# A change to a kernel

A Trainium2 kernel in raw Bass. Each change is traced through the code before it is run; then its result is given, and at the end why.

## The inputs

From the reference program:

~~~python
kernel_name = 'mk_pixart_resid_d1_seqx_r4_71a25c'
~~~

The reference program's inputs, by name, type and shape:

~~~text
x: float32 [4, 512, 512]
ctx_2048: float32 [4, 512, 512]
itok_B_779_1933: int32 [4]
L0_ffn_gate_w: float32 [8, 512]
L0_ffn_w1: float32 [8, 512, 352]
L0_ffn_w2: float32 [8, 352, 512]
L0_ffn_w3: float32 [8, 512, 352]
L0_ffn_sw1: float32 [512, 352]
L0_ffn_sw2: float32 [352, 512]
L0_ffn_sw3: float32 [512, 352]
~~~

## The kernel

This version passes the check below. Parts that the changes do not touch are left out, as marked.

~~~python
from contextlib import ExitStack
import numpy as np
import concourse.bass as bass
from concourse import mybir
ALU = mybir.AluOpType
ACT = mybir.ActivationFunctionType
AX = mybir.AxisListType
F32 = mybir.dt.float32
F32R = mybir.dt.float32r
BF16 = mybir.dt.bfloat16
I32 = mybir.dt.int32
U32 = mybir.dt.uint32
P = 128
EPS = 1e-5
HEADS = 8
DH = 64
SCALE = 1.0 / (DH ** 0.5 * float(np.log(20)))
def part_sum(part):
    return 32 if part == 2 else 16
def load_part(sp, weights, part, w, landed):
    f = weights["f"][part]
    if part < 2:
        sp.dma_start(f[:, :, :], w.rearrange("(c p) h -> p c h", p=P)).then_inc(landed, 16)
        return
    m = f.shape[1] - 1
    rows = w.shape[0]
    sp.dma_start(f[:, 0:m, :], w[0:m * P].rearrange("(m p) n -> p m n", p=P)).then_inc(landed, 16)
    sp.dma_start(f[0:rows - m * P, m, :], w[m * P:rows]).then_inc(landed, 16)
def split_high(nc, weights, part, p, made):
    f, hi = weights["f"][part], weights["hi"][p][part]
    if part < 2:
        nc.scalar.activation(hi[:, :, :], f[:, :, :], ACT.Copy).then_inc(made, 1)
        return
    m, r = f.shape[1] - 1, weights["last_rows"]
    nc.scalar.activation(hi[:, 0:m, :], f[:, 0:m, :], ACT.Copy).then_inc(made, 1)
    nc.scalar.activation(hi[0:r, m, :], f[0:r, m, :], ACT.Copy).then_inc(made, 1)
def split_low(nc, weights, part, p, made):
    f, hi, lo = weights["f"][part], weights["hi"][p][part], weights["lo"][p][part]
    if part < 2:
        nc.vector.tensor_tensor(lo[:, :, :], f[:, :, :], hi[:, :, :].bitcast(F32), ALU.subtract).then_inc(made, 1)
        return
    m, r = f.shape[1] - 1, weights["last_rows"]
    nc.vector.tensor_tensor(lo[:, 0:m, :], f[:, 0:m, :], hi[:, 0:m, :].bitcast(F32), ALU.subtract).then_inc(made, 1)
    nc.vector.tensor_tensor(lo[0:r, m, :], f[0:r, m, :], hi[0:r, m, :].bitcast(F32), ALU.subtract).then_inc(made, 1)
def attention_block(nc, ctx, dims, dram, keep):
    B, C, L = dims["B"], dims["C"], dims["L"]
    NH = B * HEADS
    NT = B * C // P
    KC = L // P
    def sb(name, shape, dt=F32):
        return ctx.enter_context(nc.sbuf_tensor(name, shape, dt))
    def sem(name):
        return ctx.enter_context(nc.semaphore(name))
    x1, xt = keep["x1"], keep["xt"]
    ident, ones_f = keep["ident"], keep["ones_f"]
    gate_t, logits_t, weights = keep["gate_t"], keep["logits_t"], keep["weights"]
    E, H = dims["E"], dims["H"]
    xd = [sb(f"xd{p}", [P, L]) for p in range(2)]
    kd = [sb(f"kd{p}", [P, L]) for p in range(2)]
    k_rows = [sb(f"k_rows{p}", [P, 4, P]) for p in range(2)]
    q_f = sb("q_f", [DH, L])
    q_hi = [sb(f"q_hi{p}", [P, L], F32R) for p in range(2)]
    q_lo = [sb(f"q_lo{p}", [P, L], F32R) for p in range(2)]
    k_hl = [sb(f"k_hl{p}", [P, L], F32R) for p in range(2)]
    k_h1 = [sb(f"k_h1{p}", [P, L], F32R) for p in range(2)]
    v_t = [sb(f"v_t{p}", [P, KC, 3, DH]) for p in range(2)]
    probs = [sb(f"probs{p}", [P, KC, L]) for p in range(2)]
    diag = sb("diag", [P, KC, P], F32R)
    numer = sb("numer", [P, L])
    sums_t = sb("sums_t", [P, L])
    recip_col = sb("recip_col", [P, L // 32])
    recip = sb("recip", [P, L])
    attn = sb("attn", [P, L])
    x_hat = [sb(f"x_hat{p}", [P, L]) for p in range(2)]
    gate_sb = sb("gate_sb", [E, L])
    neg_ident = sb("neg_ident", [P, P])
    ones_r = sb("ones_r", [P, P], F32R)
    zeros_f = sb("zeros_f", [P, L])
    stats = [sb(f"stats{p}", [P, 6]) for p in range(2)]
    mv = [sb(f"mv{p}", [P, 2]) for p in range(2)]
    rstd = [sb(f"rstd{p}", [P, 2]) for p in range(2)]
    var_e = sb("var_e", [P, 1])
    minus_half = sb("minus_half", [P, 1])
    stats2 = sb("stats2", [P, 6])
    mv2 = sb("mv2", [P, 2])
    rstd2 = sb("rstd2", [P, 2])
    qmax = [sb(f"qmax{p}", [P, KC]) for p in range(2)]
    len_i = sb("len_i", [P, B], I32)
    len_f = sb("len_f", [P, B])
    len_ln = sb("len_ln", [P, B])
    s_pair = sb("s_pair", [P, NH // 2])
    ps_max = ctx.enter_context(nc.psum_tensor("ps_max", [P, 2, L], F32))
    ps_s = ctx.enter_context(nc.psum_tensor("ps_s", [P, KC, L], F32))
    ps_o = ctx.enter_context(nc.psum_tensor("ps_o", [P, L], F32))
    ps_t = ctx.enter_context(nc.psum_tensor("ps_t", [P, KC, P], F32))
    len_landed = sem("len_landed")
    x1_landed = sem("x1_landed")
    x_landed = [sem(f"x_landed{p}") for p in range(2)]
    k_landed = [sem(f"k_landed{p}") for p in range(2)]
    rows_landed = [sem(f"k_rows_landed{p}") for p in range(2)]
    pad_stored = sem("pad_stored")
    ident_zero = sem("ident_zero")
    ident_made = sem("ident_made")
    consts_made = sem("consts_made")
    len_cast = sem("len_cast")
    len_logged = sem("len_logged")
    scale_made = sem("scale_made")
    stats_raw = sem("stats_raw")
    stats_made = sem("stats_made")
    rstd_step = sem("rstd_step")
    rstd_made = sem("rstd_made")
    qhi_made = sem("qhi_made")
    khi_made = sem("khi_made")
    kh1_made = sem("kh1_made")
    qf_made = sem("qf_made")
    qlo_made = sem("qlo_made")
    klo_made = sem("klo_made")
    max_ready = sem("max_ready")
    max_taken = sem("max_taken")
    diag_made = sem("diag_made")
    row_ready = sem("row_ready")
    row_made = sem("row_made")
    v_made = sem("v_made")
    s_ready = sem("s_ready")
    exp_done = sem("exp_done")
    pv_done = sem("pv_done")
    numer_made = sem("numer_made")
    sums_turned = sem("sums_turned")
    recip_made = sem("recip_made")
    attn_made = sem("attn_made")
    x1_made = sem("x1_made")
    stats2_raw = sem("stats2_raw")
    stats2_made = sem("stats2_made")
    rstd2_made = sem("rstd2_made")
    xhat_made = sem("xhat_made")
    xhat_stored = sem("xhat_stored")
    xt_ready = sem("xt_ready")
    xt_made = sem("xt_made")
    gate_landed = sem("gate_landed")
    gate_turned = sem("gate_turned")
    gate_made = sem("gate_made")
    logits_ready = sem("logits_ready")
    logits_made = sem("logits_made")
    w_landed = [sem(f"shared_w{n}_landed") for n in (1, 3, 2)]
    whi_made = sem("shared_whi_made")
    wlo_made = sem("shared_wlo_made")
    pool_passed, act_passed, dve_passed, sp_passed = (sem(f"{e}_passed") for e in ("pool", "act", "dve", "sp"))
    x_rows = dram["x"].rearrange("b (h d) l -> (b h) d l", d=DH)
    c_rows = dram["ctx"].rearrange("b (h d) l -> (b h) d l", d=DH)
    xn_rows = dram["xn"]
    k_pairs = dram["ctx"].rearrange("b (i g j) (a f) -> (b i) a j g f", g=4, j=32, a=4)
    head_rows = [slice(0, DH), slice(DH, P)]
    def within(i, p, ahead=0):
        return not isinstance(i, int) or 0 <= 2 * i + p + ahead < NH
    block = ctx.enter_context(nc.Block("attention"))
    @block.sync
    def _(sp):
        def load(i, b):
            for p in range(2):
                if not isinstance(i, int) or i >= 1:
                    heads = 2 * i + (p - 1)
                    if not isinstance(i, int):
                        heads = sp.snap(heads)
                    sp.wait_ge(klo_made, heads)
                    sp.wait_ge(kh1_made, heads)
                    sp.wait_ge(qlo_made, heads)
                    sp.sem_inc(sp_passed, 1)
                for half in head_rows:
                    sp.dma_start(xd[p][half, :], x_rows[2 * i + p]).then_inc(x_landed[p], 16)
                for half in head_rows:
                    sp.dma_start(kd[p][half, :], c_rows[2 * i + p]).then_inc(k_landed[p], 16)
            if not isinstance(i, int) or i >= 2:
                pairs = i - 1 if isinstance(i, int) else sp.snap(i - 1)
                sp.wait_ge(v_made, pairs)
                sp.sem_inc(sp_passed, 1)
            for a in range(4):
                sp.dma_start(k_rows[b][a * 32:(a + 1) * 32, :, :], k_pairs[i, a]).then_inc(rows_landed[b], 16)
        def store(t, b):
            sp.wait_ge(xhat_made, t + 1)
            sp.dma_start(xn_rows[bass.ts(t, P), :], x_hat[b][:, :]).then_inc(xhat_stored, 16)
        load(0, 0)
        sp.dma_start(len_i[:, :], dram["lengths"].partition_broadcast(P)).then_inc(len_landed, 16)
        sp.dma_start(gate_sb[:, :], dram["gate"]).then_inc(gate_landed, 16)
        load(1, 1)
        sp.dma_start(x1[:, :, :], dram["x"].rearrange("b (t p) l -> p (b t) l", p=P)).then_inc(x1_landed, 16)
        sp.wait_ge(consts_made, 1)
        sp.dma_start(xn_rows[NT * P:NT * P + P, :], zeros_f[:, :]).then_inc(pad_stored, 16)
        sp.dma_start(dram["out"][NT * P:NT * P + P, :], zeros_f[:, :]).then_inc(pad_stored, 16)
        load(2, 0)
        load(3, 1)
        for n, w in enumerate((dram["sw1"], dram["sw3"], dram["sw2"])):
            load_part(sp, weights, n, w, w_landed[n])
        with sp.Fori(0, (NT - 4) // 2) as k:
            for b in range(2):
                load(k * 2 + (4 + b), b)
                store(k * 2 + b, b)
        for t in range(NT - 4, NT):
            store(t, t % 2)
        sp.wait_ge(xhat_stored, 16 * NT)
        sp.wait_ge(pad_stored, 32)
    @block.gpsimd
    def _(pool):
        nc.gpsimd.memset(ident[:, :], 0.0).then_inc(ident_zero, 1)
        pool.wait_ge(ident_zero, 1)
        nc.gpsimd.affine_select(out=ident[:, :], in_=ident[:, :], compare_op=ALU.not_equal, fill=1.0, base=0,
                                pattern=[[-1, P]], channel_multiplier=1).then_inc(ident_made, 1)
        nc.gpsimd.memset(minus_half[:, :], -0.5).then_inc(ident_zero, 1)
        pool.wait_ge(ident_zero, 2)
        def inverse_sigma(made, count, mean_var, out):
            nc.gpsimd.tensor_scalar(var_e[:, :], mean_var[:, 1:2], EPS, None, ALU.add).then_inc(rstd_step, 1)
            pool.wait_ge(rstd_step, count * 2 + 1)
            nc.gpsimd.tensor_tensor(out[:, 0:1], var_e[:, :], minus_half[:, :], ALU.pow).then_inc(rstd_step, 1)
            pool.wait_ge(rstd_step, count * 2 + 2)
            pool.sem_inc(pool_passed, 1)
            nc.gpsimd.tensor_scalar(out[:, 1:2], mean_var[:, 0:1], out[:, 0:1], -1.0, ALU.mult,
                                    ALU.mult).then_inc(made, 1)
        def queries(i, p, calls):
            pool.wait_ge(stats_made, 2 * i + p + 1)
            pool.sem_inc(pool_passed, 1)
            inverse_sigma(rstd_made, calls, mv[p], rstd[p])
            pool.wait_ge(rstd_made, 2 * i + p + 1)
            pool.sem_inc(pool_passed, 1)
            nc.gpsimd.tensor_scalar(q_f[:, :], xd[p][0:DH, :], rstd[p][0:DH, 0:1], rstd[p][0:DH, 1:2], ALU.mult,
                                    ALU.add).then_inc(qf_made, 1)
            pool.wait_ge(qhi_made, 2 * i + p + 1)
            pool.wait_ge(qf_made, 2 * i + p + 1)
            nc.gpsimd.tensor_tensor(q_lo[p][0:DH, :], q_f[:, :], q_hi[p][0:DH, :].bitcast(F32),
                                    ALU.subtract).then_inc(qlo_made, 1)
            pool.wait_ge(qlo_made, 2 * i + p + 1)
            pool.sem_inc(pool_passed, 1)
        def add_attention(i):
            pool.wait_ge(attn_made, i + 1)
            nc.gpsimd.tensor_tensor(x1[:, i, :], x1[:, i, :], attn[:, :], ALU.add).then_inc(x1_made, 1)
            pool.wait_ge(x1_made, i + 1)
            pool.sem_inc(pool_passed, 1)
        def tile_sigma(t, calls):
            pool.wait_ge(stats2_made, t + 1)
            pool.sem_inc(pool_passed, 1)
            inverse_sigma(rstd2_made, calls, mv2, rstd2)
        for n in range(3):
            queries(n // 2, n % 2, n)
        pool.wait_ge(x1_landed, 16)
        def pair(i, calls):
            later = within(i, 0, 3)
            if later:
                queries(i + 1, 1, calls)
            if not isinstance(i, int) or i >= 1:
                add_attention(i - 1)
            if within(i, 0, 4):
                queries(i + 2, 0, calls + 1)
            if not isinstance(i, int) or i >= 1:
                tile_sigma(i - 1, calls + 2 if within(i, 0, 4) else calls + 1 if later else calls)
        pair(0, 3)
        with pool.Fori(1, NT - 2) as i:
            pair(i, i * 3 + 2)
        calls = (NT - 2) * 3 + 2
        pair(NT - 2, calls)
        pair(NT - 1, calls + 2)
        add_attention(NT - 1)
        tile_sigma(NT - 1, calls + 3)
    @block.scalar
    def _(act):
        def highs(i, p):
            act.wait_ge(k_landed[p], 32 * (i + 1))
            if not isinstance(i, int) or i >= 1:
                act.wait_ge(s_ready, 2 * (2 * i + p - 1))
            nc.scalar.activation(k_hl[p][:, :], kd[p][:, :], ACT.Copy).then_inc(khi_made, 1)
            act.wait_ge(rstd_made, 2 * i + p + 1)
            act.wait_ge(x_landed[p], 32 * (i + 1))
            nc.scalar.activation(q_hi[p][:, :], xd[p][:, :], ACT.Identity, scale=rstd[p][:, 0:1],
                                 bias=rstd[p][:, 1:2]).then_inc(qhi_made, 1)
            nc.scalar.activation(k_h1[p][0:DH, :], kd[p][0:DH, :], ACT.Copy).then_inc(kh1_made, 1)
        def max_row(i, p):
            act.wait_ge(row_ready, 2 * i + p + 1)
            nc.scalar.activation(q_lo[p][DH:DH + 1, :], ps_max[DH:DH + 1, 0, :], ACT.Copy).then_inc(row_made, 1)
        def exponents(i, p):
            if not isinstance(i, int) or i >= 1:
                act.wait_ge(pv_done, 2 * i + p - 1)
            for half in range(2):
                c = slice(half * KC // 2, (half + 1) * KC // 2)
                act.wait_ge(s_ready, 2 * (2 * i + p) + half + 1)
                act.sem_inc(act_passed, 1)
                nc.scalar.activation(probs[p][:, c, :], ps_s[:, c, :], ACT.Exp,
                                     scale=s_pair[:, bass.ts(i, 1)]).then_inc(exp_done, 1)
        def numerators(i, p):
            act.wait_ge(pv_done, 2 * i + p + 1)
            if not isinstance(i, int) or i >= 1:
                act.wait_ge(attn_made, i)
            rows = head_rows[p]
            nc.scalar.activation(numer[rows, :], ps_o[rows, :], ACT.Copy).then_inc(numer_made, 1)
        def tile_high(t):
            act.wait_ge(xt_ready, t + 1)
            nc.scalar.activation(xt[:, :, bass.ts(t, P)], ps_t[:, :, :], ACT.Copy).then_inc(xt_made, 1)
        def step(i, p, b):
            if within(i, p, -1):
                numerators(*((i - 1, 1) if p == 0 else (i, 0)))
            if within(i, p, 1):
                exponents(*((i, 1) if p == 0 else (i + 1, 0)))
            if p and (not isinstance(i, int) or i >= 2):
                tile_high(i - 2)
            if within(i, p, 3):
                highs(*((i + 1, 1) if p == 0 else (i + 2, 0)))
            if within(i, p, 2):
                max_row(i + 1, p)
        def weights_high(part):
            act.wait_ge(w_landed[part], part_sum(part))
            split_high(nc, weights, part, 0, whi_made)
        act.wait_ge(consts_made, 1)
        highs(0, 0)
        act.wait_ge(len_cast, 1)
        nc.scalar.activation(len_ln[:, :], len_f[:, :], ACT.Ln).then_inc(len_logged, 1)
        highs(0, 1)
        act.wait_ge(gate_turned, 1)
        nc.scalar.activation(gate_t[:, :, :], ps_t[:, :, 0:E], ACT.Copy).then_inc(gate_made, 1)
        max_row(0, 0)
        act.wait_ge(scale_made, 1)
        exponents(0, 0)
        highs(1, 0)
        max_row(0, 1)
        for i in range(4):
            step(i, 0, i % 2)
            step(i, 1, i % 2)
        with act.Fori(0, (NT - 6) // 2) as k:
            for b in range(2):
                step(k * 2 + (4 + b), 0, b)
                step(k * 2 + (4 + b), 1, b)
        step(NT - 2, 0, 0)
        step(NT - 2, 1, 0)
        weights_high(0)
        step(NT - 1, 0, 1)
        weights_high(1)
        step(NT - 1, 1, 1)
        weights_high(2)
        numerators(NT - 1, 1)
        tile_high(NT - 2)
        for q in range(dims["early_logits"]):
            act.wait_ge(logits_ready, q + 1)
            nc.scalar.activation(logits_t[:, bass.ts(q, L)], ps_max[0:E, q % 2, :], ACT.Copy).then_inc(logits_made, 1)
        tile_high(NT - 1)
    @block.vector
    def _(dve):
        nc.vector.memset(zeros_f[:, :], 0.0).then_inc(consts_made, 1)
        nc.vector.memset(ones_f[:, :], 1.0)
        for b in range(2):
            last = nc.vector.memset(v_t[b][:, :, 1, :], 1.0)
        last.then_inc(consts_made, 1)
        dve.wait_ge(consts_made, 2)
        nc.vector.tensor_copy(ones_r[:, :], ones_f[:, :])
        for p in range(2):
            nc.vector.tensor_copy(q_lo[p][DH:96, :], zeros_f[DH:96, :])
            nc.vector.tensor_copy(k_h1[p][DH:96, :], zeros_f[DH:96, :]).then_inc(consts_made, 1)
        dve.wait_ge(consts_made, 4)
        for p in range(2):
            nc.vector.tensor_scalar(k_h1[p][DH:DH + 1, :], zeros_f[DH:DH + 1, :], 1.0, None,
                                    ALU.add).then_inc(consts_made, 1)
        dve.wait_ge(ident_made, 1)
        nc.vector.tensor_scalar(neg_ident[:, :], ident[:, :], -1.0, None, ALU.mult).then_inc(consts_made, 1)
        def head_stats(i, p):
            dve.wait_ge(x_landed[p], 32 * (i + 1))
            nc.vector.bn_stats(stats[p][:, :], xd[p][:, :]).then_inc(stats_raw, 1)
            if not isinstance(i, int) or i >= 1:
                dve.wait_ge(rstd_made, 2 * i + p - 1)
            dve.wait_ge(stats_raw, 2 * i + p + 1)
            dve.sem_inc(dve_passed, 1)
            nc.vector.bn_aggr(mv[p][:, :], stats[p][:, :]).then_inc(stats_made, 1)
        def key_low(i, p):
            dve.wait_ge(khi_made, 2 * i + p + 1)
            nc.vector.tensor_tensor(k_hl[p][DH:P, :], kd[p][DH:P, :], k_hl[p][DH:P, :].bitcast(F32),
                                    ALU.subtract).then_inc(klo_made, 1)
        def values(i, b, turns):
            dve.wait_ge(rows_landed[b], 64 * (turns + 1))
            if not isinstance(i, int) or i >= 2:
                dve.wait_ge(pv_done, 2 * i - 2)
            for p in range(2):
                last = nc.vector.transpose(v_t[b][:, :, 2 * p, :].rearrange("p c (g j) -> p g c j", g=2),
                                           k_rows[b][:, 2 * p:2 * p + 2, :].rearrange("p g (j c) -> p g c j", c=KC))
            last.then_inc(v_made, 1)
        def take_max(i, p, half):
            dve.wait_ge(max_ready, 2 * (2 * i + p) + half + 1)
            nc.vector.tensor_reduce(qmax[p][:, 2 * half:2 * half + 2], ps_max[:, :, :], AX.X,
                                    ALU.max).then_inc(max_taken, 1)
        def spread_max(i, p):
            dve.wait_ge(max_taken, 2 * (2 * i + p) + 2)
            if not isinstance(i, int) or i >= 1 or p:
                dve.wait_ge(row_ready, 2 * i + p)
            nc.vector.tensor_tensor(diag[:, :, :], neg_ident[:, :].unsqueeze(1).to_broadcast([P, KC, P]),
                                    qmax[p][:, :].unsqueeze(2).to_broadcast([P, KC, P]),
                                    ALU.mult).then_inc(diag_made, 1)
        def turn_sums(i, p):
            dve.wait_ge(pv_done, 2 * i + p + 1)
            if not isinstance(i, int) or i >= 1:
                dve.wait_ge(recip_made, 2 * i - 1)
            nc.vector.transpose(sums_t[head_rows[p], :], ps_o[head_rows[1 - p], :]).then_inc(sums_turned, 1)
        def normalize(i):
            dve.wait_ge(sums_turned, 2 * i + 2)
            nc.vector.reciprocal(recip_col[:, :],
                                 sums_t[:, :].rearrange("p (b c) -> p b c", c=32)[:, :, 0]).then_inc(recip_made, 1)
            dve.wait_ge(recip_made, 2 * i + 1)
            nc.vector.transpose(recip[:, :],
                                recip_col[:, :].unsqueeze(2).to_broadcast([P, L // 32, 32])).then_inc(recip_made, 1)
            dve.wait_ge(recip_made, 2 * i + 2)
            dve.wait_ge(numer_made, 2 * i + 2)
            if not isinstance(i, int) or i >= 1:
                dve.wait_ge(x1_made, i)
            nc.vector.tensor_tensor(attn[:, :], numer[:, :], recip[:, :], ALU.mult).then_inc(attn_made, 1)
        def tile_stats(t):
            dve.wait_ge(x1_made, t + 1)
            nc.vector.bn_stats(stats2[:, :], x1[:, t, :]).then_inc(stats2_raw, 1)
            dve.wait_ge(stats2_raw, t + 1)
            dve.sem_inc(dve_passed, 1)
            nc.vector.bn_aggr(mv2[:, :], stats2[:, :]).then_inc(stats2_made, 1)
        def tile_norm(t, b):
            dve.wait_ge(rstd2_made, t + 1)
            if not isinstance(t, int) or t >= 1:
                dve.wait_ge(xhat_stored, 16 * t)
            if not isinstance(t, int) or t >= 2:
                dve.wait_ge(xt_ready, t - 1)
            nc.vector.tensor_scalar(x_hat[b][:, :], x1[:, t, :], rstd2[:, 0:1], rstd2[:, 1:2], ALU.mult,
                                    ALU.add).then_inc(xhat_made, 1)
        head_stats(0, 0)
        key_low(0, 0)
        head_stats(0, 1)
        dve.wait_ge(len_landed, 16)
        nc.vector.tensor_copy(len_f[:, :], len_i[:, :]).then_inc(len_cast, 1)
        take_max(0, 0, 0)
        key_low(0, 1)
        take_max(0, 0, 1)
        spread_max(0, 0)
        dve.wait_ge(len_logged, 1)
        nc.vector.tensor_scalar(s_pair[:, :].rearrange("p (b h) -> p b h", b=B),
                                len_ln[:, :].unsqueeze(2).to_broadcast([P, B, HEADS // 2]), SCALE, None,
                                ALU.mult).then_inc(scale_made, 1)
        values(0, 0, 0)
        take_max(0, 1, 0)
        take_max(0, 1, 1)
        spread_max(0, 1)
        head_stats(1, 0)
        key_low(1, 0)
        def step(i, p, b, turns):
            if within(i, p, -1):
                turn_sums(*((i - 1, 1) if p == 0 else (i, 0)))
            if within(i, p, 2):
                take_max(i + 1, p, 0)
            if within(i, p, 3):
                head_stats(*((i + 1, 1) if p == 0 else (i + 2, 0)))
            if within(i, p, 2):
                take_max(i + 1, p, 1)
                spread_max(i + 1, p)
            if within(i, p, 3):
                key_low(*((i + 1, 1) if p == 0 else (i + 2, 0)))
            if p == 0 and within(i, p, -1):
                normalize(i - 1)
                if within(i, p, -4):
                    tile_norm(i - 2, b)
            if p == 0 and within(i, p, 2):
                values(i + 1, 1 - b, turns + b)
            if p and within(i, p, -2):
                tile_stats(i - 1)
        for i in range(4):
            step(i, 0, i % 2, i // 2)
            step(i, 1, i % 2, i // 2)
        with dve.Fori(0, (NT - 6) // 2) as k:
            for b in range(2):
                step(k * 2 + (4 + b), 0, b, k + 2)
                step(k * 2 + (4 + b), 1, b, k + 2)
        def weights_low(part):
            dve.wait_ge(whi_made, part + 1)
            split_low(nc, weights, part, 0, wlo_made)
        step(NT - 2, 0, 0, NT // 2 - 1)
        step(NT - 2, 1, 0, NT // 2 - 1)
        step(NT - 1, 0, 1, NT // 2 - 1)
        weights_low(0)
        step(NT - 1, 1, 1, NT // 2 - 1)
        tile_norm(NT - 2, 0)
        weights_low(1)
        turn_sums(NT - 1, 1)
        normalize(NT - 1)
        dve.wait_ge(whi_made, 4)
        weights_low(2)
        tile_stats(NT - 1)
        tile_norm(NT - 1, 1)
    @block.tensor
    def _(pe):
        def max_scores(i, p, half):
            pe.wait_ge(klo_made, 2 * i + p + 1)
            pe.wait_ge(qhi_made, 2 * i + p + 1)
            if half or p or not isinstance(i, int) or i >= 1:
                pe.wait_ge(max_taken, 2 * (2 * i + p) + half)
            if half == 0 and (p or not isinstance(i, int) or i >= 1):
                pe.wait_ge(row_made, 2 * i + p)
            for j in range(2):
                last = nc.tensor.matmul(ps_max[:, j, :], q_hi[p][:, bass.ts(2 * half + j, P)], k_hl[p][:, :],
                                        start=True, stop=True)
            last.then_inc(max_ready, 1)
        def spread_row(i, p):
            pe.wait_ge(diag_made, 2 * i + p + 1)
            nc.tensor.matmul(ps_max[:, 0, :], ones_r[:, :], diag[:, :, :], start=True,
                             stop=True).then_inc(row_ready, 1)
        def chunk_keys(k, c, rows):
            return k[0:rows, c:L:KC]
        def scores(i, p):
            if p or not isinstance(i, int) or i >= 1:
                pe.wait_ge(exp_done, 2 * (2 * i + p))
            for c in range(KC):
                nc.tensor.matmul(ps_s[:, c, :], chunk_keys(k_hl[p], c, P), q_hi[p][:, :], start=True, stop=False)
            pe.wait_ge(row_made, 2 * i + p + 1)
            pe.wait_ge(kh1_made, 2 * i + p + 1)
            pe.wait_ge(qlo_made, 2 * i + p + 1)
            for c in range(KC):
                last = nc.tensor.matmul(ps_s[:, c, :], chunk_keys(k_h1[p], c, 96), q_lo[p][0:96, :],
                                        start=False, stop=True)
                if c % 2:
                    last.then_inc(s_ready, 1)
        def weigh_values(i, p, b, chunks):
            for c in chunks:
                if c == 0:
                    pe.wait_ge(v_made, i + 1)
                    if p or not isinstance(i, int) or i >= 1:
                        pe.wait_ge(numer_made, 2 * i + p)
                        pe.wait_ge(sums_turned, 2 * i + p)
                if c % 2 == 0:
                    pe.wait_ge(exp_done, 2 * (2 * i + p) + c // 2 + 1)
                last = nc.tensor.matmul(ps_o[:, :], v_t[b][:, c, p:p + 2, :], probs[p][:, c, :], start=c == 0,
                                        stop=c == KC - 1)
            if KC - 1 in chunks:
                last.then_inc(pv_done, 1)
        def turn_tile(t, b):
            pe.wait_ge(xhat_made, t + 1)
            if not isinstance(t, int) or t >= 1:
                pe.wait_ge(xt_made, t)
            for c in range(KC):
                last = nc.tensor.transpose(ps_t[:, c, :], x_hat[b][:, bass.ts(c, P)], ident[:, :])
            last.then_inc(xt_ready, 1)
        def step(i, p, b, turns):
            if within(i, p, 1):
                scores(*((i, 1) if p == 0 else (i + 1, 0)))
            if within(i, p, 2):
                max_scores(i + 1, p, 0)
            if p and within(i, p, -4):
                turn_tile(i - 2, b)
            weigh_values(i, p, b, [0])
            if within(i, p, 2):
                max_scores(i + 1, p, 1)
            weigh_values(i, p, b, [1, 2, 3])
            if within(i, p, 2):
                spread_row(i + 1, p)
        pe.wait_ge(ident_made, 1)
        pe.wait_ge(consts_made, 7)
        max_scores(0, 0, 0)
        pe.wait_ge(gate_landed, 16)
        for c in range(KC):
            last = nc.tensor.transpose(ps_t[:, c, 0:E], gate_sb[:, bass.ts(c, P)], ident[0:E, 0:E])
        last.then_inc(gate_turned, 1)
        max_scores(0, 0, 1)
        spread_row(0, 0)
        scores(0, 0)
        max_scores(0, 1, 0)
        max_scores(0, 1, 1)
        spread_row(0, 1)
        for i in range(4):
            step(i, 0, i % 2, i // 2)
            step(i, 1, i % 2, i // 2)
        with pe.Fori(0, (NT - 6) // 2) as k:
            for b in range(2):
                step(k * 2 + (4 + b), 0, b, k + 2)
                step(k * 2 + (4 + b), 1, b, k + 2)
        for i in range(NT - 2, NT):
            step(i, 0, i % 2, i // 2)
            step(i, 1, i % 2, i // 2)
        turn_tile(NT - 2, 0)
        pe.wait_ge(row_made, NH)
        for q in range(dims["early_logits"]):
            pe.wait_ge(xt_made, (q + 1) * (L // P))
            for c in range(KC):
                last = nc.tensor.matmul(ps_max[0:E, q % 2, :], gate_t[:, c, :], xt[:, c, bass.ts(q, L)], start=c == 0,
                                        stop=c == KC - 1)
            last.then_inc(logits_ready, 1)
        turn_tile(NT - 1, 1)
def experts_block(nc, ctx, dims, dram, keep):
    T, L, E, H = dims["T"], dims["L"], dims["E"], dims["H"]
    NT = T // P
    GROUP = 2 * P
    NS = T // GROUP
    NX = 2 * T // GROUP + E - 1
    KC = L // P
    MH = -(-H // P)
    HR = [min(P, H - m * P) for m in range(MH)]
    assert NS == 8 and NX % 2 == 1 and KC == 4 and MH == 3 and E == 8
    def sb(name, shape, dt=F32):
        return ctx.enter_context(nc.sbuf_tensor(name, shape, dt))
    def ps(name, shape, dt=F32):
        return ctx.enter_context(nc.psum_tensor(name, shape, dt))
    def sem(name):
        return ctx.enter_context(nc.semaphore(name))
# ... lines 595 to 622 left out
    before = sb("before", [P, E])
# ... lines 624 to 647 left out
    S = {n: sem(n) for n in names}
# ... lines 649 to 652 left out
    LAST = NS + NX - 1
    def at_least(v, bound):
        return not isinstance(v, int) or v >= bound
    def at_most(v, bound):
        return not isinstance(v, int) or v <= bound
    def run(eng, step, between=None):
        for G in range(2):
            step(G, G)
            if between is not None and G == 0:
                between()
        with eng.Fori(1, (NS - 2) // 2) as k:
# ... lines 664 to 673 left out
    def _(sp):
        def load(k, w, parts):
            for part in parts:
                if k is not None and at_least(k, 2):
                    if part < 2:
                        sp.wait_ge(S["upper_lo_made"], 2 * k - 3 + part)
                    else:
                        sp.wait_ge(S["lower_lo_made"], 2 * k - 2)
                load_part(sp, weights, part, w[part], w_landed[part])
        def load_group(s, parts):
            e = sp.value_load(group_e[0:1, bass.ds(s, 1)], min_val=0, max_val=E - 1)
            load(s + 1, [dram["w1"][e], dram["w3"][e], dram["w2"][e]], parts)
        def store(t):
            sp.wait_ge(S["y_taken"], t + 1)
            sp.dma_start(out[bass.ts(t, P), :], x1[:, t, :]).then_inc(S["out_stored"], 16)
# ... lines 689 to 704 left out
        load_group(NX - 1, (2,))
    @block.gpsimd
    def _(pool):
        nc.gpsimd.memset(upper[:, :], 1.0).then_inc(S["upper_zero"], 1)
        pool.wait_ge(S["upper_zero"], 1)
        nc.gpsimd.affine_select(out=upper[:, :], in_=upper[:, :], compare_op=ALU.is_gt, fill=0.0, base=0,
                                pattern=[[1, P]], channel_multiplier=-1).then_inc(S["upper_made"], 1)
        nc.gpsimd.iota(iota_e[:, :], [[1, E]], base=0, channel_multiplier=0,
                       allow_small_or_imprecise_dtypes=True).then_inc(S["iota_made"], 1)
        nc.gpsimd.iota(iota_g[:, :], [[1, NX + 1]], base=0, channel_multiplier=0,
                       allow_small_or_imprecise_dtypes=True).then_inc(S["iota_made"], 1)
        nc.gpsimd.iota(entry[:, :, :, 0], [[P, NT], [0, 2]], base=0, channel_multiplier=1).then_inc(S["entry_iota"], 1)
        nc.gpsimd.iota(table[:, :, 0], [[0, 2 * NX]], base=T, channel_multiplier=1).then_inc(S["entry_iota"], 1)
        nc.gpsimd.iota(table[:, :, 1], [[0, 2 * NX]], base=0, channel_multiplier=0).then_inc(S["entry_iota"], 1)
        pool.wait_ge(S["entry_iota"], 3)
        table_dram = slot_table.rearrange("(g p) w -> p g w", p=P)
# ... lines 721 to 724 left out
        for i in range(NT):
            for j in range(2):
                nc.gpsimd.indirect_dma_start(
                    slot_table, bass.IndirectOffsetOnAxis(ap=dest[:, j, i:i + 1], axis=0), entry[:, i, j, :],
                    None).then_inc(S["table_filled"], 16)
# ... lines 730 to 732 left out
        def slots_for(s, slots, made):
            if not isinstance(s, int):
                pool.sem_inc(S["gather_passed"], 1)
            nc.gpsimd.tensor_copy(slots[:, :, :], table[:, bass.ts(s, 2), :]).then_inc(made, 1)
        def fetch(s, p):
            if at_least(s, 2):
                pool.wait_ge(S["turned"], 2 * (s - 1))
            slots_for(s, slots_in[p], S["ins_made"])
            pool.wait_ge(S["ins_made"], s + 1)
            pool.sem_inc(S["gather_passed"], 1)
            for j in range(2):
                nc.gpsimd.indirect_dma_start(
                    x_rows[:, 2 * p + j, :], None, xn,
                    bass.IndirectOffsetOnAxis(ap=slots_in[p][:, j, 0:1], axis=0)).then_inc(x_landed[p], 16)
        def add(s, p):
            for j in range(2):
                pool.wait_ge(S["y_taken"], 2 * (NS + s) + j + 1)
                if j or at_least(s, 1):
                    pool.wait_ge(S["add_done"], 16 * (2 * s + j))
                pool.sem_inc(S["gather_passed"], 1)
                nc.gpsimd.indirect_dma_start(
                    out, bass.IndirectOffsetOnAxis(ap=slots_out[p][:, j, 0:1], axis=0), y_sb[j][:, :], None,
                    compute_op=ALU.add).then_inc(S["add_done"], 16)
        def step(s, p):
            add(s, p)
            if at_most(s, NX - 4):
                fetch(s + 3, 1 - p)
            if at_most(s, NX - 3):
                pool.wait_ge(S["add_done"], 32 * (s + 1))
                slots_for(s + 2, slots_out[p], S["outs_made"])
# ... lines 763 to 776 left out
    def _(act):
        def split_x(G, b, j, s=None):
            if at_least(G, 2):
                act.wait_ge(S["hu_ready"], 3 * (G - 1))
            if s is None:
                source = xt[:, :, bass.ds(G * GROUP + j * P, P)]
            else:
                act.wait_ge(S["turned"], 2 * s + j + 1)
                source = ps_x[j][:, :, :]
            nc.scalar.activation(x_hi[b][:, :, bass.ts(j, P)], source, ACT.Copy).then_inc(S["xhi_made"], 1)
        def gate(G, m):
            act.wait_ge(S["hu_ready"], 3 * G + m + 1)
            if at_least(G, 1):
                act.wait_ge(S["gf_made"], 3 * G + m - 2)
            nc.scalar.activation(silu[0:HR[m], m, :], ps_h[m][0:HR[m], 0, :], ACT.Silu).then_inc(S["silu_made"], 1)
        def weight_y(G, s, p):
            for j in range(2):
                act.wait_ge(S["y_ready"], 2 * G + j + 1)
                act.wait_ge(S["outs_made"], s + 1)
                if at_least(s, 1):
                    act.wait_ge(S["add_done"], 16 * (2 * s - 1 + j))
                nc.scalar.activation(y_sb[j][:, :], ps_y[j][:, :], ACT.Copy,
                                     scale=slots_out[p][:, j, 1:2].bitcast(F32)).then_inc(S["y_taken"], 1)
        def upper_high(k, p, part):
            act.wait_ge(S["hu_ready"], 3 * (k + (NS - 2)))
            act.wait_ge(w_landed[part], 16 * k)
            split_high(nc, weights, part, p, S["upper_hi_made"])
        def lower_high(k, p):
            act.wait_ge(S["y_ready"], 2 * (k + (NS - 2)))
            act.wait_ge(w_landed[2], 32 * k)
            split_high(nc, weights, 2, p, S["lower_hi_made"])
# ... lines 808 to 818 left out
        def step(G, b, s=None, h=None):
            routed_2 = s is not None and at_least(s, -2) and at_most(s, NX - 3)
            if routed_2:
                upper_high(s + 3, 1 - b, 0)
                upper_high(s + 3, 1 - b, 1)
            if at_most(G, LAST - 1):
                gate(G + 1, 0)
            if s is not None and at_least(s, 0):
                weight_y(G, s, b)
            if s is None:
                for j in range(2):
                    split_x(G + 2, b, j)
            elif routed_2:
                for j in range(2):
                    split_x(G + 2, b, j, s + 2)
            if s is not None and at_least(s, -1) and at_most(s, NX - 2):
                lower_high(s + 2, b)
            if at_most(G, LAST - 1):
                gate(G + 1, 1)
                gate(G + 1, 2)
        run(act, step)
    @block.vector
    def _(dve):
        def split_x(G, b, j, s=None):
            dve.wait_ge(S["xhi_made"], 2 * G + j + 1)
            source = xt[:, :, bass.ds(G * GROUP + j * P, P)] if s is None else ps_x[j][:, :, :]
            nc.vector.tensor_tensor(x_lo[b][:, :, bass.ts(j, P)], source, x_hi[b][:, :, bass.ts(j, P)].bitcast(F32),
                                    ALU.subtract).then_inc(S["xlo_made"], 1)
        def hidden(G, m):
            r = HR[m]
            dve.wait_ge(S["silu_made"], 3 * G + m + 1)
            nc.vector.tensor_tensor(g_f[0:r, m, :], silu[0:r, m, :], ps_h[m][0:r, 1, :],
                                    ALU.mult).then_inc(S["gf_made"], 1)
            dve.wait_ge(S["gf_made"], 3 * G + m + 1)
            if at_least(G, 1):
                dve.wait_ge(S["y_ready"], 2 * G)
            nc.vector.tensor_copy(g_hi[0:r, m, :], g_f[0:r, m, :]).then_inc(S["ghi_made"], 1)
            dve.wait_ge(S["ghi_made"], 3 * G + m + 1)
            nc.vector.tensor_tensor(g_lo[0:r, m, :], g_f[0:r, m, :], g_hi[0:r, m, :].bitcast(F32),
                                    ALU.subtract).then_inc(S["glo_made"], 1)
        def add_x1(G):
            for j in range(2):
                dve.wait_ge(S["y_ready"], 2 * G + j + 1)
                t = G * 2 + j
                nc.vector.tensor_tensor(x1[:, t, :], ps_y[j][:, :], x1[:, t, :], ALU.add).then_inc(S["y_taken"], 1)
        def upper_low(k, p, part):
            dve.wait_ge(S["upper_hi_made"], 2 * k - 1 + part)
            split_low(nc, weights, part, p, S["upper_lo_made"])
        def lower_low(k, p):
            dve.wait_ge(S["lower_hi_made"], 2 * k)
            split_low(nc, weights, 2, p, S["lower_lo_made"])
# ... lines 870 to 904 left out
        def places():
# ... lines 906 to 908 left out
            def routed(ins):
                steps[0] += 1
                ins.then_inc(S["route_step"], 1)
                dve.wait_ge(S["route_step"], steps[0])
# ... lines 913 to 916 left out
            routed(nc.vector.tensor_copy(before[:, 1:E], running[:, 0:E - 1, NT - 1]))
            routed(nc.vector.tensor_tensor(count[:, :], running[:, :, NT - 1], before[:, :], ALU.subtract))
            routed(nc.vector.tensor_scalar(need[:, :], count[:, :], 1.0 / GROUP, 0.5 - 0.5 / GROUP, ALU.mult, ALU.add))
            routed(nc.vector.tensor_scalar(need_up[:, :], need[:, :], 8388608.0, None, ALU.add))
# ... lines 921 to 925 left out
            nc.vector.tensor_scalar(group_e[:, :], group_f[:, :], float(E - 1), None, ALU.min).then_inc(S["group_made"], 1)
            routed(nc.vector.tensor_tensor(starts[:, :], ends[:, :], need[:, :], ALU.subtract))
            routed(nc.vector.scalar_tensor_tensor(starts[:, :], starts[:, :], float(GROUP), before[:, :], ALU.mult,
                                                  ALU.subtract))
            routed(nc.vector.tensor_tensor(place_a[:, :, :].rearrange("p e i -> p (e i)"),
                                           running[:, :, :].rearrange("p e i -> p (e i)"), totals, ALU.subtract))
            routed(nc.vector.tensor_tensor(place_a[:, :, :], place_a[:, :, :], ranks, ALU.add))
            routed(nc.vector.tensor_tensor(place_a[:, :, :], place_a[:, :, :],
# ... lines 934 to 939 left out
        def step(G, b, s=None, h=None):
            routed_2 = s is not None and at_least(s, -2) and at_most(s, NX - 3)
            if routed_2:
                upper_low(s + 3, 1 - b, 0)
                upper_low(s + 3, 1 - b, 1)
            if s is None or not at_least(s, 0):
                add_x1(G)
            if at_most(G, LAST - 1):
                hidden(G + 1, 0)
            if s is None:
                for j in range(2):
                    split_x(G + 2, b, j)
            elif routed_2:
                for j in range(2):
                    split_x(G + 2, b, j, s + 2)
            if s is not None and at_least(s, -1) and at_most(s, NX - 2):
                lower_low(s + 2, b)
            if at_most(G, LAST - 1):
                hidden(G + 1, 1)
                hidden(G + 1, 2)
# ... lines 960 to 968 left out
    def _(pe):
# ... lines 970 to 1000 left out
        def turn(s, h, p):
            pe.wait_ge(x_landed[p], 32 * (h + 1))
            for j in range(2):
                if at_least(s, 1):
                    pe.wait_ge(S["xlo_made"], 2 * (s + NS) + j - 1)
                for c in range(KC):
                    last = nc.tensor.transpose(ps_x[j][:, c, :], x_rows[:, 2 * p + j, bass.ts(c, P)], ident[:, :])
                last.then_inc(S["turned"], 1)
# ... lines 1009 to 1019 left out
        def count_ranks():
            pe.wait_ge(S["either_made"], 1)
            pe.wait_ge(S["upper_made"], 1)
            pe.wait_ge(S["consts_set"], 1)
            by_expert = either[:, :, :].rearrange("p i e -> p e i")
            nc.tensor.matmul(ps_r[:, 1, :], upper[:, :], by_expert, start=True, stop=True)
            nc.tensor.matmul(ps_r[:, 2, :], ones_b[:, :], by_expert, start=True, stop=True).then_inc(S["ranks_ready"], 1)
        def step(G, b, s=None, h=None):
            routed, routed_1 = s is not None and at_least(s, 0), s is not None and at_least(s, -1)
            set_1 = (s + 2, b) if routed_1 else (None, 0)
            if at_most(G, LAST - 1):
                up(G + 1, 1 - b, [0], *set_1)
            if isinstance(G, int) and G == 0:
                count_ranks()
            down(G, *((s + 1, 1 - b) if routed else (None, 0)))
            if s is not None and at_least(s, -2) and at_most(s, NX - 3):
                turn(s + 2, h + 1, b)
            if at_most(G, LAST - 1):
                up(G + 1, 1 - b, [1, 2], *set_1)
        run(pe, step)
def build(nc, ins, out):
    x = ins["x"]
    B, C, L = x.shape
    E, _, H = ins["L0_ffn_w1"].shape
    T = B * C
    NT = T // P
    NX = 2 * T // (2 * P) + E - 1
    dims = {"B": B, "C": C, "L": L, "T": T, "E": E, "H": H, "routed_scale": 2.5, "early_logits": 2}
    dram = {
# ... lines 1049 to 1051 left out
        "xn": nc.dram_tensor("xn", (T + P, L), F32, kind="Internal").ap(),
        "slots": nc.dram_tensor("slots", (NX * 2 * P, 2), U32, kind="Internal").ap(),
    }
    with ExitStack() as common:
        def sb(name, shape, dt=F32):
            return common.enter_context(nc.sbuf_tensor(name, shape, dt))
# ... lines 1058 to 1062 left out
        KC, MH = L // P, -(-H // P)
# ... lines 1064 to 1070 left out
_INS = ['x', 'ctx_2048', 'itok_B_779_1933', 'L0_ffn_gate_w', 'L0_ffn_w1', 'L0_ffn_w2', 'L0_ffn_w3', 'L0_ffn_sw1',
        'L0_ffn_sw2', 'L0_ffn_sw3']
def kernel(**inputs):
# ... lines 1074 to 1077 left out
    for name in _INS:
        a = np.ascontiguousarray(inputs[name])
        arrays[f"in_{name}_dram"] = a
        aps[name] = nc.dram_tensor(f"in_{name}_dram", a.shape, mybir.dt.from_np(a.dtype), kind="ExternalInput").ap()
    shape = inputs["x"].shape
    rows = shape[0] * shape[1]
    out = nc.dram_tensor("out_0_dram", (rows + P, shape[2]), F32, kind="ExternalOutput").ap()
# ... lines 1085 to 1088 left out
~~~

## The check

Each version is built for the chip and then run in the instruction-level simulator with its race detector on. The run must end, and the outputs must be finite and agree with the reference within bounds. A version can fail by a data race, a semaphore race, a deadlock, NaN or inf, wrong values, a read of memory that it has not written, or a refusal by the build. The simulator fills memory that was never written with NaN and refuses most reads of bytes that still belong to an earlier tile. The race detector takes semaphore waits and drains, with what follows from them, as order. Queue order serves between TensorE's matmuls and transposes, except in the row-tile case below; on another engine it does not order a compute instruction's write after an earlier compute instruction's read, whatever the distance. It also counts as data races, when nothing orders them, two engines on one PSUM bank and 32-partition quadrant, reads included; two matmuls from different row tiles of one tiling mode into one bank and quadrant; and two Pool instructions in which different Q7 cores both read or both write the same 16 partitions, the cores being counted from each operand's start partition. A wait on an engine's compute instruction covers its earlier compute instructions. Most reads of SBUF or PSUM bytes last written under another tensor's name are refused, padding included.

## Change 1, to the kernel above

~~~diff
--- before.py
+++ after.py
@@ -162,8 +162,8 @@
                     if not isinstance(i, int):
                         heads = sp.snap(heads)
                     sp.wait_ge(klo_made, heads)
+                    sp.wait_ge(qlo_made, heads)
                     sp.wait_ge(kh1_made, heads)
-                    sp.wait_ge(qlo_made, heads)
                     sp.sem_inc(sp_passed, 1)
                 for half in head_rows:
                     sp.dma_start(xd[p][half, :], x_rows[2 * i + p]).then_inc(x_landed[p], 16)
@@ -218,6 +218,9 @@
             pool.wait_ge(stats_made, 2 * i + p + 1)
             pool.sem_inc(pool_passed, 1)
             inverse_sigma(rstd_made, calls, mv[p], rstd[p])
+            pool.wait_ge(khi_made, 2 * i + p + 1)
+            nc.gpsimd.tensor_tensor(k_hl[p][DH:P, :], kd[p][DH:P, :], k_hl[p][DH:P, :].bitcast(F32),
+                                    ALU.subtract).then_inc(klo_made, 1)
             pool.wait_ge(rstd_made, 2 * i + p + 1)
             pool.sem_inc(pool_passed, 1)
             nc.gpsimd.tensor_scalar(q_f[:, :], xd[p][0:DH, :], rstd[p][0:DH, 0:1], rstd[p][0:DH, 1:2], ALU.mult,
@@ -363,10 +366,6 @@
             dve.wait_ge(stats_raw, 2 * i + p + 1)
             dve.sem_inc(dve_passed, 1)
             nc.vector.bn_aggr(mv[p][:, :], stats[p][:, :]).then_inc(stats_made, 1)
-        def key_low(i, p):
-            dve.wait_ge(khi_made, 2 * i + p + 1)
-            nc.vector.tensor_tensor(k_hl[p][DH:P, :], kd[p][DH:P, :], k_hl[p][DH:P, :].bitcast(F32),
-                                    ALU.subtract).then_inc(klo_made, 1)
         def values(i, b, turns):
             dve.wait_ge(rows_landed[b], 64 * (turns + 1))
             if not isinstance(i, int) or i >= 2:
@@ -418,12 +417,10 @@
             nc.vector.tensor_scalar(x_hat[b][:, :], x1[:, t, :], rstd2[:, 0:1], rstd2[:, 1:2], ALU.mult,
                                     ALU.add).then_inc(xhat_made, 1)
         head_stats(0, 0)
-        key_low(0, 0)
         head_stats(0, 1)
         dve.wait_ge(len_landed, 16)
         nc.vector.tensor_copy(len_f[:, :], len_i[:, :]).then_inc(len_cast, 1)
         take_max(0, 0, 0)
-        key_low(0, 1)
         take_max(0, 0, 1)
         spread_max(0, 0)
         dve.wait_ge(len_logged, 1)
@@ -435,7 +432,6 @@
         take_max(0, 1, 1)
         spread_max(0, 1)
         head_stats(1, 0)
-        key_low(1, 0)
         def step(i, p, b, turns):
             if within(i, p, -1):
                 turn_sums(*((i - 1, 1) if p == 0 else (i, 0)))
@@ -446,13 +442,11 @@
             if within(i, p, 2):
                 take_max(i + 1, p, 1)
                 spread_max(i + 1, p)
-            if within(i, p, 3):
-                key_low(*((i + 1, 1) if p == 0 else (i + 2, 0)))
             if p == 0 and within(i, p, -1):
                 normalize(i - 1)
                 if within(i, p, -4):
                     tile_norm(i - 2, b)
-            if p == 0 and within(i, p, 2):
+            if p and within(i, p, 1):
                 values(i + 1, 1 - b, turns + b)
             if p and within(i, p, -2):
                 tile_stats(i - 1)
~~~

### Trace

1. Hunks in order.
- SP `load`: the waits on `qlo_made` and `kh1_made` swap places; the values are unchanged.
- Pool `queries`: gains `wait_ge(khi_made, 2*i+p+1)` and a subtract on `k_hl[p][DH:P]` and `kd[p][DH:P]`, incrementing `klo_made`.
- DVE: `key_low` is removed with its `khi_made` wait, as are its prologue calls (0,0), (0,1), (1,0) and its call in `step`.
- DVE `step`: `values(i+1, 1-b, turns+b)` moves from p=0 to p=1; it touches `k_rows`, `v_t`, `rows_landed`, `pv_done`, `v_made`.

2. SP swap. All three waits still precede the same DMAs, so the order among them is immaterial.

3. Legality. `k_hl` and `kd` are SBUF, so Pool may touch them. Pool already writes the F32R `q_lo` with a `bitcast(F32)` input through the same `tensor_tensor` subtract. All three operands start at partition 64, a quadrant boundary.

4. Counts. Head n = 2i+p. Pool's `queries` runs heads 0, 1, 2, then `pair(i)` runs 2i+3 and 2i+4 under `within`. With NH = 2·NT, `pair(NT-2)` runs head NH-1 only. `klo_made` reaches n+1 per head, as PE's `max_scores` and SP's `heads` expect.

5. Ordering of the new subtract. `khi_made` n+1 follows ACT's copy, which waited on `k_landed` and on `s_ready`, 2(n-1), meaning `scores` of head n-2 has finished reading `k_hl[p]`. Readers: `max_scores` waits on `klo_made`, and `scores` follows it on PE. The refill of `kd` waits on `klo_made`. Each access to these buffers has its wait.

6. Deadlock? In `highs` the `khi_made` copy comes before `act.wait_ge(rstd_made…)`, and Pool has already issued `inverse_sigma`. For head n, ACT's `highs(n)` sits in step n-3, after `exponents(n-2)`. That needs PE `scores(n-2)`, which needs `qlo_made` n-1 from an earlier `queries`. Pool already waited on `qhi_made` from the same `highs`, so only an earlier ACT point is added. PE `max_scores(n)` already waited on `qhi_made`; `klo_made` additionally needs Pool to reach `queries(n)`, which `rstd_made` n+1 already required. No cycle forms.

7. Pool neighbours: do different Q7 cores touch the same 16 partitions? The Trainium skill (GPSIMD Engine Reference) states that consecutive Pool instructions are no barrier between cores. The check counts cores from each operand's start, so the subtract uses cores 0–3 on partitions 64–127.
- Before it: the last `inverse_sigma` instruction reads `mean_var[:,0:1]` and `out[:,0:1]` and writes `out[:, 1:2]` on 128 partitions, incrementing `rstd_made`. Core 4 serves partitions 64–79.
- The subtract comes before `pool.wait_ge(rstd_made, 2*i+p+1)`. The only wait between is `khi_made`, and that ACT copy precedes ACT's own `rstd_made` wait for this head.
- For head 0, ACT has waited only on `consts_made` and `k_landed`. For later heads, `s_ready` covers only head n-2.
- So core 4 reading and writing `rstd` on partitions 64–79 and core 0 reading and writing `k_hl` on partitions 64–79 are unordered. The rule as stated is on partitions, not bytes.
- After it: `q_f` and `q_lo` use partitions 0–63, disjoint. The `qlo_made` wait covers the subtract before any later 128-partition instruction.
- The passing code has every Pool operand starting at partition 0, and it ends `queries` with that wait.
The pair meets the rule at head 0.

8. Moved `values`. The guard at p=1 is 2i+2 < NH, the same as before, so i+1 ≤ NT-1. `rows_landed[1-b]` keeps 64·(turns+b+1): for i=0, 64; for i=1, 128. `values(j)` waits `pv_done` 2j-2, covering pair j-2's reads of `v_t[b]`. PE needs `v_made` j+1 at step (j,0), and DVE step (j-1,1) needs only PE step (j-1,1) work before it.
Does SP block? `load(i)` waits `v_made` i-1, that is `values(i-2)` at DVE step (i-3,1). `head_stats(i,0)` comes at step (i-2,1), later. `tile_norm(t)` waits on store t-1, which follows `load(t+3)` and needs `values(t+1)` at step (t,1), before step (t+2,0). This closes.

9. Removed `khi_made` wait on DVE. It ordered later DVE work after ACT's progress. PSUM uses keep their own waits: `take_max` through `max_ready`, which follows `row_made`. One pair remains: `turn_sums` reads `ps_o[head_rows[1-p]]` while `numerators` reads `ps_o[head_rows[p]]`, different quadrants. `mv` and `stats` keep `rstd_made` and `stats_raw`.

10. Weighing. The counts, legality and `values` move hold. The fault expected is step 7: two Pool instructions with different cores on partitions 64–127 and no wait between them, on every schedule from head 0. A pass would follow only if the rule needed overlapping bytes. The forecast is a data race.

Verdict before the run: it fails with a data race (chance of passing: 30 in 100).

### Result

The version failed with a data race.

~~~text
RaceCondition: Serialization hazard (Pool instruction with Q7 core 4 reading SBUF partitions 64-79 then Pool instruction with Q7 core 0 reading SBUF partitions 64-79): the earlier instruction is Pool instruction #11 and engine Pool is only synchronized with Pool instructions through #10 when the current instruction issues; two Q7 cores both reading, or both writing, the same 16 SBUF partitions at the same time can corrupt data and hang the Pool engine (seen on trn2 hardware). Make the Pool engine wait for the earlier instruction's completion before it issues the current one.
Earlier instruction:
I-302 :  PL TensorScalarPtr out=[dt.float32@rstd0_set+1:[[2, 128], [1, 1]]] in=[dt.float32@mv0_set:[[2, 128], [1, 1]], dt.float32@rstd0_set:[[2, 128], [1, 1]], -1] op0=AluOpType.mult reverse0=False op1=AluOpType.mult reverse1=False apply_transpose=False is_tensor_scalar_addr=False is_scalar_tensor_tensor=False is_tensor_tensor_scan=False negate_second_output=False  update:S[rstd_made]++1
Current instruction:
I-304 :  PL TensorTensor wait:S[khi_made]>=1 out=[dt.float32r@k_hl0_set+32768:[[512, 64], [1, 512]]] in=[dt.float32@kd0_set+32768:[[512, 64], [1, 512]], dt.float32@k_hl0_set+32768:[[512, 64], [1, 512]]] op=AluOpType.subtract  update:S[klo_made]++1
~~~

## Trying a fix

Trace step 7 found this fault. I-302 is the last `inverse_sigma` instruction, Pool #11, whose core 4 serves partitions 64-79; I-304, the new subtract, uses core 0 there and waits only on `khi_made>=1`. The existing `rstd_made` wait must stand before the subtract.

~~~diff
--- before.py
+++ after.py
@@ -219,9 +219,9 @@
             pool.sem_inc(pool_passed, 1)
             inverse_sigma(rstd_made, calls, mv[p], rstd[p])
+            pool.wait_ge(rstd_made, 2 * i + p + 1)
+            pool.sem_inc(pool_passed, 1)
             pool.wait_ge(khi_made, 2 * i + p + 1)
             nc.gpsimd.tensor_tensor(k_hl[p][DH:P, :], kd[p][DH:P, :], k_hl[p][DH:P, :].bitcast(F32),
                                     ALU.subtract).then_inc(klo_made, 1)
-            pool.wait_ge(rstd_made, 2 * i + p + 1)
-            pool.sem_inc(pool_passed, 1)
             nc.gpsimd.tensor_scalar(q_f[:, :], xd[p][0:DH, :], rstd[p][0:DH, 0:1], rstd[p][0:DH, 1:2], ALU.mult,
                                     ALU.add).then_inc(qf_made, 1)
~~~

The `rstd_made` wait now completes every earlier 128-partition Pool instruction before the subtract issues. The following `q_f` and `q_lo` instructions stay on partitions 0-63, and the closing `qlo_made` wait covers the subtract. No count or buffer changes, and ACT posts `khi_made` before it waits for this head's `rstd_made`, so no cycle is added. The remaining risk is a fault hidden behind the first message, from the moved `values` or DVE's dropped `khi_made` wait; recounting finds none. Chance of passing: 85 in 100.

The patched version passed the check.

The run confirms that waiting on `rstd_made` before the subtract removes the reported pair, and no second fault showed; the patched version was not run on a chip. It cures the fault with an existing wait. It gives up only the overlap of the subtract with the last `inverse_sigma` instruction. The subtract, with its `khi_made` wait, could also stand just after the `q_f` instruction, where the `rstd_made` wait precedes it and the `qlo_made` wait still covers it; that order was not run.

## Why change 1 failed

The deciding rule comes from the check and the message: cores are counted from each operand's start, and two cores may not both read or both write the same 16 partitions unordered. In the passing kernel the subtract ran on VectorE, outside that rule, and in `queries` the wait `pool.wait_ge(rstd_made, ...)` directly followed the last `inverse_sigma` instruction.

The message reports corruption and hangs seen on trn2.

The trace in hindsight. Step 7 decided the case and holds. The result settles the doubt of step 10: the two instructions share no tensor, so overlapping bytes are not needed. Step 7's claim that every Pool operand starts at partition 0 holds for the printed lines; parts of `experts_block` are left out. The patched version keeps the moved `values`, which agrees with step 8 in the simulator. It adds no wait on `klo_made` to Pool, which agrees with step 7 that the `qlo_made` wait covers the subtract.

To carry over. When an instruction is moved onto Pool, count the Q7 cores from each operand's start partition. Check that Pool's waits cover every earlier Pool instruction in which a different core reads 16 partitions that the moved instruction also reads, or writes 16 partitions that it also writes, even when the tensors differ. Check the same for each later Pool instruction against the moved one.
